# A change to a kernel

A Trainium2 kernel in raw Bass. Each change is traced through the code before it is run; then its result is given, and at the end why.

## The inputs

The reference program's inputs, by name, type and shape:

~~~text
L0_attn_x: float32 [4, 1024, 128]
L0_attn_ln_w: float32 [128]
L0_attn_ln_b: float32 [128]
L0_attn_W_in: float32 [128, 512]
L0_attn_conv_w: float32 [256, 1, 4]
L0_attn_conv_b: float32 [256]
L0_attn_W_xproj: float32 [256, 136]
L0_attn_W_dt: float32 [8, 256]
L0_attn_b_dt: float32 [256]
L0_attn_A_log: float32 [256, 64]
L0_attn_D: float32 [256]
L0_attn_W_out: float32 [256, 128]
L0_ffn_wqkv: float32 [2, 128, 1536]
L0_ffn_q_scale: float32 [2, 64]
L0_ffn_k_scale: float32 [2, 64]
L0_ffn_wo: float32 [2, 512, 128]
L0_ffn_ln_g: float32 [2, 128]
L0_ffn_ln_b: float32 [2, 128]
L0_ffn_w1: float32 [2, 128, 682]
L0_ffn_b1: float32 [2, 682]
L0_ffn_w2: float32 [2, 341, 128]
L0_ffn_b2: float32 [2, 128]
L0_c: float32 [4, 128]
L0_wmod: float32 [128, 768]
~~~

## The kernel

This version passes the check below. Parts that the changes do not touch are left out, as marked.

~~~python
from contextlib import ExitStack
import numpy as np
import concourse.bass as bass
from concourse import mybir
F32 = mybir.dt.float32
BF16 = mybir.dt.bfloat16
ALU = mybir.AluOpType
ACT = mybir.ActivationFunctionType
AX = mybir.AxisListType.X
P = 128
NB = 4
L = 1024
BANK = 512
NC2 = L // BANK
D = 128
HALVES = 2
DI = HALVES * P
NS = 64
TAPS = 4
RANK = D // 16
GRP = 32
# ... lines 22 to 25 left out
WIN = 64
NW = L // WIN
PAIRS = HEADS // 2
INNER = HEADS * DH
HID = int(D * 4 * 2 / 3)
FB = 3
FROWS = [min(P, HID - P * f) for f in range(FB)]
TOK = L // P
BLOCKS = 2 * PAIRS
STEPS = NC2 * BLOCKS
# ... lines 36 to 41 stand in the diff
EXP = "exp_and_others"
LOG = "natural_log"
LN2 = float(np.log(2.0))
NORM_SHIFT = 20
LN_SLACK = 2e-7
class Steps:
    def __init__(self, eng, sem):
        self.eng, self.sem, self.base, self.k, self.outer = eng, sem, 0, 0, []
    def done(self, inst):
        inst.then_inc(self.sem, 1)
        self.k += 1
    def wait(self):
        self.eng.wait_ge(self.sem, self.base + self.k)
    def enter(self, var, per):
        self.outer.append((self.base, self.k, per))
        self.base, self.k = self.base + self.k + var * per, 0
    def leave(self, times):
# ... lines 59 to 76 stand in the diff
        def sem(name):
            return ctx.enter_context(nc.semaphore(name))
        ps = ctx.enter_context(nc.psum_tensor("ps", [P, 8, BANK], F32))
# ... lines 80 to 86 stand in the diff
        lnC = sb("lnC", [P, L])
        mod = sb("mod", [P, 6, NB])
        gate = sb("gate", [P, 2, NB])
        gtmp = sb("gtmp", [P, 2, 2, NB])
        silu_c = sb("silu_c", [P, NB])
        vec_s = sb("vec_s", [P, sum(VECS.values())])
        at, col = {}, 0
# ... lines 94 to 97 left out
        epsv = sb("epsv", [P, 4])
# ... lines 99 to 108 left out
        select = carve(GRP * P // 2).bitcast(BF16).rearrange("p (a n) -> p a n", a=GRP)
# ... lines 110 to 119 left out
        hres = carve(L)
        xn = carve(L + TAPS - 1)
        xT = carve3(NB, L)
        wmod_s = hC[0].rearrange("p a n -> p (a n)")[:, 0:6 * D]
# ... lines 124 to 140 left out
        heads = carve3(BLOCKS, 3 * GRP)
        unhead = carve(BLOCKS * P // 2).bitcast(BF16).rearrange("p (a n) -> p a n", a=BLOCKS)
        mask = carve3(2, 2 * WIN)
# ... lines 144 to 161 left out
        nparts = carve(BANK // 2).bitcast(BF16)
        smax = carve3(2, QUAD)
        ssum = carve3(2, QUAD)
        srec = carve3(2, QUAD)
# ... lines 166 to 185 stand in the diff
                       (w_x, W_xproj.rearrange("(m p) n -> p m n", p=P)),
                       (w_dt[0:RANK], W_dt),
                       (w_out, W_out.rearrange("(m p) n -> p m n", p=P))]
        phase_loads = [(heads, k_heads), (mask, k_mask)]
        def attn_loads(l):
            return [(w_qkv, wqkv[l]), (tables, k_tables)]
        def ffn_loads(l):
            full = (FB - 1) * P
# ... lines 194 to 198 left out
        def passed(eng):
            eng.sem_inc(s["marks"], 1)
        def table(act, name):
            passed(act)
            act.preload_act_table_set(name)
        block = ctx.enter_context(nc.Block())
        N_LN_MAMBA = 3
        @block.sync
        def _(sp):
            for dst, src in mod_loads:
                sp.dma_start(dst, src).then_inc(s["mod_in"], 16)
            for b in range(NB):
                sp.dma_start(xT[:, b, :], x[:, b, :]).then_inc(s["x_in"], 16)
            for dst, src in mamba_loads:
                sp.dma_start(dst, src).then_inc(s["mamba_in"], 16)
# ... lines 214 to 220 stand in the diff
            for l in range(LAYERS):
                if l:
                    sp.wait_ge(s["ss_ps"], STEPS * NB * l + 2)
                    sp.wait_ge(s["halves_ok"], STEPS * NB * l + 2)
                    sp.wait_ge(s["v_ps"], NW * NB * l)
                for dst, src in attn_loads(l):
                    sp.dma_start(dst, src).then_inc(s["attn_in"], 16)
                if l:
                    sp.wait_ge(s["f_out"], NC2 * NB * l + 1)
                for dst, src in ffn_loads(l):
                    sp.dma_start(dst, src).then_inc(s["ffn_in"], 16)
            sp.wait_ge(s["attn_ok"], NC2 * LAYERS * NB)
            sp.dma_start(xend, x1_dram).then_inc(s["x1_back"], 16)
            for b in range(NB):
                sp.wait_ge(s["end_ok"], b + 1)
                sp.dma_start(out[:, b, :], xend[:, b, :]).then_inc(s["stored"], 16)
# ... lines 237 to 251 stand in the diff
            for j in range(6):
                mm = pe.matmul(ps[:, 7, j * NB:(j + 1) * NB], wmod_s[:, j * D:(j + 1) * D], silu_c[:],
                               start=True, stop=True)
            mm.then_inc(s["mod_ps"], 1)
            pe.wait_ge(s["x_in"], 16 * NB)
            for name in ("y_acc", "ss_ps", "pt_ps", "o_ps"):
                pe.sem_inc(s[name], 2)
# ... lines 259 to 269 stand in the diff
                            mm = pe.matmul(ps[:, 2 * m + ch, :], w_taps[:, k, m * P:(m + 1) * P],
                                           xn[:, ch * BANK + k:ch * BANK + k + BANK],
                                           start=(k == 0), stop=(k == TAPS - 1))
                    mm.then_inc(s["xc_ps"], 1)
                for m in range(HALVES):
                    for ch in range(NC2):
                        o = ch * BANK + TAPS - 1
                        mm = pe.matmul(ps[:, 4 + 2 * m + ch, :], w_in[:, DI + m * P:DI + (m + 1) * P],
                                       xn[:, o:o + BANK], start=True, stop=True)
                    mm.then_inc(s["z_ps"], 1)
                pe.wait_ge(s["u_ok"], HALVES * b + HALVES)
                for ch in range(NC2):
                    for m in range(HALVES):
                        mm = pe.matmul(ps[0:RANK, ch, :], w_x[:, m, 0:RANK], chunk(u[:, m, :], ch),
                                       start=(m == 0), stop=(m == HALVES - 1))
                mm.then_inc(s["dtr_ps"], 1)
                def spread(g, first):
                    for ch in range(NC2):
                        for m in range(HALVES):
                            mm = pe.matmul(ps[0:3 * GRP, first + ch, :],
# ... lines 290 to 292 left out
                def dt_proj(m, first):
                    for ch in range(NC2):
                        mm = pe.matmul(ps[:, first + ch, :], w_dt[0:RANK, m * P:(m + 1) * P],
# ... lines 296 to 312 left out
                def spread_b(n, par, G):
                    pe.wait_ge(s["dbu_ok"], G + 1)
                    for ch in range(NC2):
                        mm = pe.matmul(ps[:, 4 + ch, :], select[0:3 * GRP, n, :],
                                       bcs[0:3 * GRP, par, ch * BANK:(ch + 1) * BANK], start=True, stop=True)
                    mm.then_inc(s["b_ps"], 1)
                def spread_c(n, par, G):
                    pe.wait_ge(s["c_ok"], G + 1)
                    for ch in range(NC2):
                        mm = pe.matmul(ps[:, 6 + ch, :], select[0:3 * GRP, n, :],
                                       bcs[0:3 * GRP, 2 + par, ch * BANK:(ch + 1) * BANK], start=True, stop=True)
                    mm.then_inc(s["c_ps"], 1)
                def sum_states(par, G):
                    pe.wait_ge(s["hc_ok"], G + 3)
                    for m in range(HALVES):
                        for ch in range(NC2):
                            mm = pe.matmul(ps[:, 2 * m + ch, :], ident[:], chunk(hC[par][:, m, :], ch),
# ... lines 330 to 348 left out
                for ch in range(NC2):
                    for m in range(HALVES):
                        mm = pe.matmul(ps[:, 4 + ch, :], w_out[:, m, :], chunk(zs[:, m, :], ch),
# ... lines 352 to 373 left out
            def inverse(I, f):
                ch, j = f // BLOCKS, f % BLOCKS
                pe.wait_ge(s["norm_ok"], NC2 * I + ch + 1)
                pe.wait_ge(s["qk_ok"], STEPS * I + f + 1)
                pe.matmul(ps[:, 5, :], unhead[0:3 * GRP, j, :], nparts[0:3 * GRP, :],
                          start=True, stop=True).then_inc(s["inv_ps"], 1)
            def scores(I, g):
                quad, hp = g // PAIRS, g % PAIRS
                ch = quad * QUAD // CQ
                pe.wait_ge(s["masked"], GROUPS * I + g + 1)
                pe.wait_ge(s["qk_ok"], STEPS * I + ch * BLOCKS + 2 * hp + 3)
                for i in range(QUAD):
                    w = quad * QUAD + i
                    mm = pe.matmul(ps[:, g % 2, i * P:(i + 1) * P], qbd[:, hp, w, :],
                                   kT[:, hp, w * WIN:(w + 2) * WIN], start=True, stop=True)
                mm.then_inc(s["sim_ps"], 1)
            def turn(I, g):
# ... lines 391 to 393 left out
                for i in range(QUAD):
                    mm = pe.transpose(ps[:, 2 + g % 2, i * P:(i + 1) * P], pr[:, g % 2, i * P:(i + 1) * P],
                                      ident[:])
                mm.then_inc(s["pt_ps"], 1)
            def weigh(I, g):
# ... lines 399 to 402 left out
                for i in range(QUAD):
                    mm = pe.matmul(ps[:, 4, i * P:(i + 1) * P], vtok[:, quad * QUAD + i, hp * P:(hp + 1) * P],
                                   pT[:, g % 2, i * P:(i + 1) * P], start=True, stop=True)
                mm.then_inc(s["o_ps"], 1)
            def out_proj(I, ch, bank):
                pe.wait_ge(s["o_ok"], GROUPS * I + (ch + 1) * GROUPS // NC2 + 1)
                for hp in range(PAIRS):
                    mm = pe.matmul(ps[:, bank, :], w_o[:, hp, :], oT[:, hp, :],
                                   start=(hp == 0), stop=(hp == PAIRS - 1))
                mm.then_inc(s["wo_ps"], 1)
            def ffn_piece(J, step):
                if step not in FFN_AT:
# ... lines 415 to 430 stand in the diff
                    if f:
                        pe.wait_ge(s["av_ok"], FB * K + f)
                        pe.wait_ge(s["g_ok"], FB * K + f)
                    elif ch:
                        pe.wait_ge(s["f_out"], K + 1)
                    pe.matmul(ps[0:rows, 6, :], w_1[:, o:o + rows], fin, start=True, stop=True)
                    pe.matmul(ps[0:rows, 7, :], w_1[:, HID + o:HID + o + rows], fin,
                              start=True, stop=True).then_inc(s["ag_ps"], 1)
# ... lines 439 to 445 stand in the diff
                    mm.then_inc(s["w2_ps"], 1)
            def body(I, J):
                pe.wait_ge(s["hs_ok"], I + 1)
                pe.wait_ge(s["pt_ok"], GROUPS * I + 2)
                for st in range(STEPS + 1):
# ... lines 451 to 457 stand in the diff
                            pe.wait_ge(s["attn_ok"], NC2 * J + 2)
                        inverse(I, 2 * (st - min(INV_AT)))
                    if st < NW:
                        values(I, st)
                    if st >= 1:
                        norms(I, st - 1)
# ... lines 464 to 484 stand in the diff
                pe.wait_ge(s["ffn_in"], 16 * N_FFN * (l + 1))
                body(l * NB, None)
                passed(pe)
# ... lines 488 to 494 stand in the diff
        @block.scalar
# ... lines 496 to 509 stand in the diff
            act.wait_ge(s["mamba_in"], 16 * len(mamba_loads))
            table(act, EXP)
            own.done(act.activation(A, A, ACT.Exp))
            own.wait()
# ... lines 514 to 520 stand in the diff
                layer_norm(b * N_LN_MAMBA + 1)
                for m in range(HALVES):
                    act.wait_ge(s["xc_ps"], HALVES * b + m + 1)
                    act.activation(u[:, m, :], banks(2 * m), ACT.Silu, bias=at["conv_b"][:, m:m + 1]).then_inc(s["u_ok"], 1)
                for m in range(HALVES):
                    act.wait_ge(s["z_ps"], HALVES * b + m + 1)
                    act.activation(zs[:, m, :], banks(4 + 2 * m), ACT.Silu).then_inc(s["zs_ok"], 1)
# ... lines 528 to 535 left out
                def softplus(m):
                    act.wait_ge(s["dt_ps"], HALVES * b + m + 1)
                    own.done(act.activation(spX[:, m, :], banks(4 * m), ACT.Identity, bias=at["b_dt"][:, m:m + 1]))
                    own.wait()
# ... lines 540 to 567 left out
            def squares(I, st):
# ... lines 569 to 575 left out
            def norm_piece(I, ch, k):
                K = NC2 * I + ch
                rows = slice(0, 3 * GRP)
                if k == 0:
# ... lines 580 to 583 left out
                    act.activation(nlog[rows, :], ps[rows, 4, :], ACT.Ln, scale=float(2 ** NORM_SHIFT),
                                   bias=epsv[rows, 2:3]).then_inc(s["norm_log"], 1)
                    table(act, EXP)
                    act.wait_ge(s["norm_log"], K + 1)
                    act.activation(ninv[rows, :], nlog[rows, :], ACT.Exp, scale=-0.5,
                                   bias=epsv[rows, 3:4]).then_inc(s["norm_exp"], 1)
# ... lines 590 to 608 left out
            def heads_out(I, g):
                quad, hp = g // PAIRS, g % PAIRS
                act.wait_ge(s["o_ps"], GROUPS * I + g + 3)
                if g == GROUPS // NC2:
                    act.wait_ge(s["wo_ps"], NC2 * I + 1)
# ... lines 614 to 619 left out
            def ffn_piece(l, J, step):
                if step in GELU_AT:
                    K = NC2 * J + GELU_AT[step]
                    act.wait_ge(s["g_ok"], FB * K + FB)
                    table(act, GELU)
                    act.activation(gbuf, gbuf, ACT.Gelu).then_inc(s["gelu_ok"], 1)
                    table(act, EXP)
                if step not in FFN_AT:
# ... lines 628 to 648 stand in the diff
                act.wait_ge(s["o_ps"], GROUPS * I + 2)
                for st in range(STEPS + 1):
                    if st < STEPS:
                        squares(I, st)
# ... lines 653 to 672 left out
            with act.Fori(0, LAYERS) as l:
# ... lines 674 to 676 left out
                    body(l, l * NB + b, l * NB + b - 1)
                for step in range(GROUPS):
                    ffn_piece(l, l * NB + NB - 1, step)
# ... lines 680 to 696 stand in the diff
            for par in range(2):
                dve.memset(dA[par][:, :, 0:1], 0.0)
            dve.memset(xn[:, 0:TAPS - 1], 0.0).then_inc(s["consts_ok"], 1)
            dve.wait_ge(s["mod_ps"], 1)
            dve.tensor_copy(mod[:].rearrange("p a b -> p (a b)"), ps[:, 7, 0:6 * NB]).then_inc(s["mod_sb"], 1)
            dve.wait_ge(s["mod_sb"], 1)
            for j in range(2):
# ... lines 704 to 706 left out
                own.wait()
                own.done(dve.tensor_tensor(gtmp[:, j, 0, :], gtmp[:, j, 0, :], g, ALU.max))
                own.done(dve.tensor_scalar(gtmp[:, j, 1, :], g, 0.0, 2.0, ALU.is_ge, ALU.mult))
                own.wait()
                own.done(dve.tensor_scalar(gtmp[:, j, 0, :], gtmp[:, j, 0, :], 0.25, None, ALU.max))
                own.wait()
                own.done(dve.scalar_tensor_tensor(gate[:, j, :], gtmp[:, j, 1, :], -1.0, gtmp[:, j, 0, :],
                                                  ALU.add, ALU.mult))
            own.wait()
            dve.wait_ge(s["mamba_in"], 16 * len(mamba_loads))
            dve.wait_ge(s["mod_in"], 16 * len(mod_loads))
# ... lines 718 to 720 left out
            for m in range(HALVES):
                for r in range(3):
                    dve.tensor_copy(w_bc[:, m, :, r, :],
                                    w_x[:, m, RANK:].rearrange("p (g n) -> p g n", n=GRP))
                own.done(dve.tensor_scalar(diagD[:, m, :], ident[:], at["D"][:, m:m + 1], None, ALU.mult))
# ... lines 726 to 738 stand in the diff
                    dve.wait_ge(s["bc_hi"], NG * b + g + 1)
                    dve.tensor_tensor(r1[0:3 * GRP, g % 2, :], banks([2, 4, 6, 2][g], rows=slice(0, 3 * GRP)),
                                      bcs[0:3 * GRP, g, :], ALU.subtract).then_inc(s["bc_r1"], 1)
                    dve.wait_ge(s["bc_mid"], NG * b + g + 1)
                    dve.tensor_tensor(bcs[2 * GRP:3 * GRP, g, :], r1[2 * GRP:3 * GRP, g % 2, :],
                                      bcs[2 * GRP:3 * GRP, g, :], ALU.subtract).then_inc(s["bc_ok"], 1)
# ... lines 745 to 748 left out
                own.wait()
                own.done(dve.tensor_tensor(spT, spT, spY, ALU.mult))
                own.wait()
                own.done(dve.scalar_tensor_tensor(spT, spT, -0.5, spY, ALU.add, ALU.mult))
                own.wait()
                own.done(dve.scalar_tensor_tensor(spT, spT, 1.0, spY, ALU.add, ALU.mult))
                own.wait()
                own.done(dve.scalar_tensor_tensor(spT, spL, -LN_SLACK, spT, ALU.add, ALU.max))
                own.wait()
# ... lines 758 to 785 left out
                dve.tensor_tensor(zs, ps[:, 0:4, :].rearrange("p (a c) n -> p a (c n)", a=HALVES), zs, ALU.mult)\
                    .then_inc(s["gated"], 1)
                dve.wait_ge(s["mix_ps"], b + 1)
                own.done(dve.tensor_tensor(lnA[:], banks(4), hres, ALU.add))
# ... lines 790 to 803 stand in the diff
            dve.memset(gbuf, 0.0)
            def shift_to(dst, b):
                dve.tensor_copy(dst[0:DH, :], hf[0:DH, b, :])
                return dve.tensor_copy(dst[DH:P, 1:L], hf[DH:P, b, 0:L - 1])
            def halves(I, st):
# ... lines 809 to 811 left out
                cols = slice(ch * BANK, (ch + 1) * BANK)
# ... lines 813 to 817 left out
            def norm_piece(I, ch, k):
                K = NC2 * I + ch
                rows = slice(0, 3 * GRP)
                if k == 0:
                    dve.wait_ge(s["norm_exp"], K + 1)
# ... lines 823 to 832 left out
            def scaled(I, f):
                ch, j = f // BLOCKS, f % BLOCKS
                hp, n = j // 2, STEPS * I + f
                dve.wait_ge(s["inv_ps"], n + 1)
                dve.wait_ge(s["raw_ok"], n + 3)
                if j % 2:
                    kk = kT[:, hp, WIN + ch * BANK:WIN + (ch + 1) * BANK]
                    dve.tensor_tensor(kk, kk, ps[:, 5, :], ALU.mult).then_inc(s["qk_ok"], 1)
                else:
                    for h in range(2):
                        rows = slice(h * DH, (h + 1) * DH)
                        win = "p (w i) -> p w i"
                        tt = dve.tensor_tensor(qbd[rows, hp, ch * CQ:(ch + 1) * CQ, h * WIN:(h + 1) * WIN],
                                               qraw[ch][rows, hp, :].rearrange(win, i=WIN),
                                               ps[rows, 5, :].rearrange(win, i=WIN), ALU.mult)
                    tt.then_inc(s["qk_ok"], 1)
# ... lines 849 to 868 left out
            def row_sum(I, g):
                dve.wait_ge(s["exp_ok"], GROUPS * I + g + 3)
                dve.tensor_reduce(ssum[:, g % 2, :], ex[:, g % 2, :].rearrange("p (w j) -> p w j", j=P),
                                  AX, ALU.add).then_inc(s["sum_ok"], 1)
# ... lines 873 to 877 left out
            def attn_add(I, b, ch, bank):
                cols = slice(ch * BANK, (ch + 1) * BANK)
                dve.wait_ge(s["wo_ps"], NC2 * I + ch + 1)
                dve.tensor_tensor(hf[:, b, cols], hf[:, b, cols], ps[:, bank, :], ALU.add).then_inc(s["attn_ok"], 1)
            def close(J, b):
                attn_add(J, b, 1, 5)
                dve.wait_ge(s["attn_ok"], NC2 * J + 2)
                passed(dve)
                dve.memset(fs[DH:P, 0:1], 0.0)
                shift_to(fs, b).then_inc(s["fs_ok"], 1)
            def ffn_piece(l, J, b, step):
                ll = bass.ds(l, 1)
                if step not in FFN_AT:
# ... lines 891 to 905 stand in the diff
                    dve.wait_ge(s["ag_ps"], FB * K + f + 1)
                    dve.tensor_scalar(abuf[0:rows, f * BANK:(f + 1) * BANK], ps[0:rows, 6, :],
                                      b1s[0:rows, ll, 0, f], None, ALU.add).then_inc(s["av_ok"], 1)
                if what == "w2":
                    cols = slice(ch * BANK, (ch + 1) * BANK)
                    dve.wait_ge(s["w2_ps"], K + 1)
                    dve.scalar_tensor_tensor(hf[:, b, cols], ps[:, 6, :], at["b2"][:, ll], hf[:, b, cols],
                                             ALU.add, ALU.add).then_inc(s["f_out"], 1)
            def body(l, b, I, J):
                dve.wait_ge(s["f_out"], NC2 * NB * l + 1)
# ... lines 916 to 919 left out
                dve.wait_ge(s["prob_ok"], GROUPS * I + 2)
# ... lines 921 to 930 left out
                dve.wait_ge(s["raw_ok"], STEPS * (I + 1) + 2)
                for g in range(GROUPS + 3):
# ... lines 933 to 937 left out
                    if g < GROUPS:
                        shift_in(I, g)
                    if 1 <= g <= GROUPS:
# ... lines 941 to 952 stand in the diff
                for t in range(4):
                    dve.tensor_scalar(tables[:, t, :], tables[:, t, :], qv[:, bass.ds(l, 1), t], None, ALU.mult)\
# ... lines 955 to 960 left out
                J = l * NB + NB - 1
# ... lines 962 to 964 left out
            dve.wait_ge(s["f_out"], NC2 * LAYERS * NB + 1)
            dve.wait_ge(s["x1_back"], 16)
            for b in range(NB):
                dve.scalar_tensor_tensor(xend[:, b, :], hf[:, b, :], gate[:, 1, b:b + 1], xend[:, b, :],
# ... lines 969 to 977 stand in the diff
                        pool.wait_ge(s["h_ok"], G + 3)
                        pool.wait_ge(s["c_ok"], G + 2)
# ... lines 980 to 989 stand in the diff
                ch, j = st // BLOCKS, st % BLOCKS
                hp, n = j // 2, STEPS * I + st
                dst = kT[:, hp, WIN + ch * BANK:WIN + (ch + 1) * BANK] if j % 2 else qraw[ch][:, hp, :]
                pool.wait_ge(s["halves_ok"], n + 3)
                pool.tensor_tensor(dst, qcos[:, st % 2, :], qsin[:, st % 2, :], ALU.add).then_inc(s["raw_ok"], 1)
            def probs(I, g):
                n = GROUPS * I + g
                pool.wait_ge(s["rsum_ok"], n + 1)
                pool.wait_ge(s["pt_ps"], n + 1)
                pool.tensor_tensor(pr[:, g % 2, :].rearrange("p (w j) -> p w j", j=P),
# ... lines 1000 to 1005 stand in the diff
                    for f in {0: (0,), 1: (1, 2)}.get(step - at_step, ()):
                        pool.wait_ge(s["gelu_ok"], K + 1)
                        pool.wait_ge(s["av_ok"], FB * K + FB)
                        rows, cols = FROWS[f], slice(f * BANK, (f + 1) * BANK)
                        tt = pool.tensor_tensor(abuf[0:rows, cols], abuf[0:rows, cols], gbuf[0:rows, cols], ALU.mult)
                        if f == FB - 1:
                            tt.then_inc(s["ff_ok"], 1)
            def body(I, J):
# ... lines 1014 to 1019 stand in the diff
            with pool.Fori(0, LAYERS) as l:
                pool.wait_ge(s["attn_in"], 16 * N_ATTN * (l + 1))
                passed(pool)
# ... lines 1023 to 1025 left out
                    pool.tensor_copy(r4[:, :, a, :], w4[:, :, 1 - a, :]).then_inc(s["weights_ok"], 1)
                body(l * NB, None)
                passed(pool)
# ... lines 1029 to 1034 stand in the diff
def packed_vectors(a):
    half = DH // 2
    qk = []
# ... lines 1038 to 1045 left out
    named = {"ln_w": a["L0_attn_ln_w"], "ln_b": a["L0_attn_ln_b"], "c": a["L0_c"], "conv_b": a["L0_attn_conv_b"],
             "b_dt": a["L0_attn_b_dt"], "D": a["L0_attn_D"], "qk": np.stack(qk), "ln_g": a["L0_ffn_ln_g"],
             "ln_b2": a["L0_ffn_ln_b"], "b2": a["L0_ffn_b2"], "b1": b1}
# ... lines 1049 to 1055 stand in the diff
            for r in range(3):
                heads[h * DH:(h + 1) * DH, j, r * GRP + 2 * j + h] = 1.0
    spread = np.ascontiguousarray(heads.transpose(2, 1, 0))
    select = np.zeros((3 * GRP, GRP, P), np.float32)
# ... lines 1060 to 1063 left out
    own = np.where(j <= i, np.float32(0), no)
    prev = np.where(j >= i, np.float32(0), no)
    mask = np.stack([np.concatenate([prev, own], 1), np.concatenate([np.full_like(own, no), own], 1)], 1)
    mask = np.concatenate([mask, mask], 0).astype(np.float32)
# ... lines 1068 to 1072 left out
    power = (t - L // 2) / np.float32(WIN // 2)
    scale = base[None, :] ** power[:, None]
    angle, scale = (np.concatenate([a, a], 1).T for a in (angle, scale))
    sign = np.where(np.arange(DH) < DH // 2, -1.0, 1.0).astype(np.float32)[:, None]
# ... lines 1077 to 1083 stand in the diff
    from concourse.bass_utils import run_bass_kernel_spmd
    nc = bacc.Bacc("TRN2", target_bir_lowering=False, num_devices=1)
    a = {n: np.asarray(v) for n, v in inputs.items()}
    arrays = {"x": np.ascontiguousarray(a["L0_attn_x"].transpose(2, 0, 1)), "vecs": packed_vectors(a)}
# ... lines 1088 to 1097 left out
~~~

## The check

Each version is built for the chip and then run in the instruction-level simulator with its race detector on. The run must end, and the outputs must be finite and agree with the reference within bounds. A version can fail by a data race, a semaphore race, a deadlock, NaN or inf, wrong values, a read of memory that it has not written, or a refusal by the build. The simulator fills memory that was never written with NaN and refuses most reads of bytes that still belong to an earlier tile.

## Change 1, to the kernel above

~~~diff
--- before.py
+++ after.py
@@ -36,6 +36,7 @@
 QUAD = 4
 GROUPS = PAIRS * NW // QUAD
 CQ = NW // NC2
+TILES = BANK // P
 LAG = 3
 EPS = 1e-5
 GELU = "gelu_and_others"
@@ -59,18 +60,18 @@
         base, k, per = self.outer.pop()
         assert self.k == per, (self.k, per)
         self.base, self.k = base, k + per * times
-FFN_AT = {0: ("mean", 0, 0), 1: ("var", 0, 0), 2: ("ag", 0, 0), 3: ("ag", 0, 1), 4: ("ag", 0, 2),
-          5: ("mean", 1, 0), 6: ("var", 1, 0), 7: ("w2", 0, 0),
-          8: ("ag", 1, 0), 9: ("ag", 1, 1), 10: ("ag", 1, 2), 13: ("w2", 1, 0)}
-GELU_AT = {5: 0, 11: 1}
-WO_AT = 12
+FFN_AT = {0: ("dev", 0, 0), 1: ("var", 0, 0), 2: ("norm", 0, 0), 3: ("ag", 0, 0), 4: ("ag", 0, 1),
+          5: ("ag", 0, 2), 6: ("dev", 1, 0), 7: ("var", 1, 0), 8: ("norm", 1, 0), 9: ("w2", 0, 0),
+          10: ("ag", 1, 0), 11: ("ag", 1, 1), 12: ("ag", 1, 2), 15: ("w2", 1, 0)}
+GELU_AT = {6: 0, 13: 1}
+WO_AT = 11
 NORM_AT = (8, 10, 11)
 INV_AT = (13, 14, 15, 16)
-FINAL_AT = 3
+FINAL_AT = {3: (0,), 4: (1, 2), 5: (3,), 6: (4,), 7: (5,), 8: (6,), 9: (7,)}
 VECS = {"ln_w": 1, "ln_b": 1, "c": NB, "conv_b": HALVES, "b_dt": HALVES, "D": HALVES, "qk": 4 * LAYERS,
         "ln_g": LAYERS, "ln_b2": LAYERS, "b2": LAYERS, "b1": 2 * FB * LAYERS}
 def adaln_block(nc, x, vecs, W_in, conv_w, W_xproj, W_dt, A_log, W_out, wqkv, wo, w1, w2, wmod,
-                k_ident, k_ones, k_heads, k_spread, k_select, k_mask, k_tables, out):
+                k_ident, k_centre, k_heads, k_spread, k_select, k_mask, k_tables, out):
     with ExitStack() as ctx:
         def sb(name, shape, dt=F32):
             return ctx.enter_context(nc.sbuf_tensor(name, shape, dt))
@@ -80,7 +81,11 @@
         def banks(first, n=NC2, rows=slice(0, P)):
             return ps[rows, first:first + n, :].rearrange("p a b -> p (a b)")
         ident = sb("ident", [P, P])
-        mean_w = sb("mean_w", [P, P])
+        centre = sb("centre", [P, P])
+        mean_col = sb("mean_col", [P, 1])
+        ln_var = sb("ln_var", [P, NC2, TILES])
+        rstd = sb("rstd", [P, NC2, TILES])
+        minus_half = sb("minus_half", [P, 1])
         hf = sb("hf", [P, NB, L])
         lnA = sb("lnA", [P, L])
         lnB = sb("lnB", [P, L])
@@ -166,20 +171,20 @@
         xend = qbd.rearrange("p a w n -> p (a w n)")[:, 0:NB * L].rearrange("p (b n) -> p b n", b=NB)
         fs = lnA
         fdev, fsq = lnB[:, 0:BANK], lnB[:, BANK:]
-        frstd, fin = lnC[:, 0:BANK], lnC[:, BANK:]
+        fnorm, fin = lnC[:, 0:BANK], lnC[:, BANK:]
         x1_dram = nc.dram_tensor("x1_parked", (P, NB, L), F32, kind="Internal").ap()
         names = """consts_in mod_in mamba_in select_in silu_c mod_ps mod_sb consts_ok prep_ok a_ok
-            x_in ln_mean ln_dev ln_sq ln_var ln_rstd hres_ok xn_ok xc_ps z_ps u_ok zs_ok
+            x_in ln_dev ln_sq ln_var_ps ln_eps ln_rstd ln_bc hres_ok xn_ok xc_ps z_ps u_ok zs_ok
             dtr_ps dtr_ok bc_ps bc_hi bc_r1 bc_mid bc_ok dt_ps sp_ok du_ok
             b_ps dbu_ok c_ps c_ok da_ok h_ok hc_ok y_acc gated mix_ps x1_ok batch_ok
             attn_in ffn_in weights_ok hs_ok v_ps v_ok qk_ps sq_ok ss_ps halves_ok raw_ok
             norm_log norm_exp norm_min norm_hi norm_rest norm_mid norm_ok inv_ps qk_ok
             sim_ps masked max_ok shifted exp_ok sum_ok rsum_ok prob_ok pt_ps pt_ok o_ps o_ok wo_ps attn_ok fs_ok
-            f_mean f_dev f_sq f_var f_log f_rstd f_norm f_in ag_ps av_ok g_ok gelu_ok ff_ok w2_ps f_out
+            f_dev f_sq f_kept f_var f_eps f_rstd f_bc f_norm f_in ag_ps av_ok g_ok gelu_ok ff_ok w2_ps f_out
             parked x1_back end_ok stored
-            vec_step act_step marks""".split()
+            vec_step act_step pool_step marks""".split()
         s = {n: sem(n) for n in names}
-        mod_loads = [(vec_s[:], vecs), (wmod_s, wmod), (mean_w[:], k_ones), (ident[:], k_ident)]
+        mod_loads = [(vec_s[:], vecs), (wmod_s, wmod), (centre[:], k_centre), (ident[:], k_ident)]
         mamba_loads = [(w_in, W_in),
                        (convw, conv_w.rearrange("d o k -> o (d k)").broadcast_to([P, DI * TAPS])),
                        (A, A_log.rearrange("(m p) n -> p m n", p=P)),
@@ -214,7 +219,7 @@
             for b in range(NB):
                 sp.wait_ge(s["x1_ok"], b + 1)
                 sp.dma_start(x1_dram[:, b, :], xT[:, b, :]).then_inc(s["parked"], 16)
-            sp.wait_ge(s["batch_ok"], NB + 1)
+            sp.wait_ge(s["batch_ok"], NC2 * NB + 1)
             sp.wait_ge(s["parked"], 16 * NB)
             for dst, src in phase_loads:
                 sp.dma_start(dst, src).then_inc(s["consts_in"], 16)
@@ -237,15 +242,28 @@
             sp.wait_ge(s["stored"], 16 * NB)
         @block.tensor
         def _(pe):
-            def layer_norm(src, q):
+            def variances(bank, squares, t0):
+                for t in range(TILES):
+                    mm = pe.matmul(ps[:, bank, t:t + 1], squares[:, t0 + t * P:t0 + (t + 1) * P], mean_col[:],
+                                   start=True, stop=True)
+                return mm
+            def on_all_rows(bank, ch):
+                for t in range(TILES):
+                    mm = pe.matmul(ps[:, bank, t * P:(t + 1) * P], rstd[:, ch, t:t + 1].broadcast_to([P, P]),
+                                   ident[:], start=True, stop=True)
+                return mm
+            def layer_norm(src, q, ready=None):
                 for ch in range(NC2):
-                    mm = pe.matmul(ps[:, 6 + ch, :], mean_w[:], src(ch), start=True, stop=True)
-                mm.then_inc(s["ln_mean"], 1)
-                pe.wait_ge(s["ln_sq"], q + 1)
+                    if ready is not None:
+                        pe.wait_ge(s["hres_ok"], ready + ch)
+                    pe.matmul(ps[:, 4 + ch, :], centre[:], src(ch), start=True, stop=True)\
+                        .then_inc(s["ln_dev"], 1)
                 for ch in range(NC2):
-                    mm = pe.matmul(ps[:, 6 + ch, :], mean_w[:], lnB[:, ch * BANK:(ch + 1) * BANK],
-                                   start=True, stop=True)
-                mm.then_inc(s["ln_var"], 1)
+                    pe.wait_ge(s["ln_sq"], NC2 * q + ch + 1)
+                    variances(6 + ch, lnB, ch * BANK).then_inc(s["ln_var_ps"], 1)
+                for ch in range(NC2):
+                    pe.wait_ge(s["ln_rstd"], NC2 * q + ch + 1)
+                    on_all_rows(6 + ch, ch).then_inc(s["ln_bc"], 1)
             def chunk(ap, ch):
                 return ap[:, ch * BANK:(ch + 1) * BANK]
             pe.wait_ge(s["silu_c"], 1)
@@ -259,11 +277,10 @@
             pe.wait_ge(s["select_in"], 16)
             pe.wait_ge(s["prep_ok"], 1)
             with pe.Fori(0, NB) as b:
-                pe.wait_ge(s["batch_ok"], b + 1)
+                pe.wait_ge(s["batch_ok"], NC2 * b + 1)
                 layer_norm(lambda ch: xT[:, b, ch * BANK:(ch + 1) * BANK], b * N_LN_MAMBA)
-                pe.wait_ge(s["hres_ok"], b + 1)
-                layer_norm(lambda ch: chunk(hres, ch), b * N_LN_MAMBA + 1)
-                pe.wait_ge(s["xn_ok"], b + 1)
+                layer_norm(lambda ch: chunk(hres, ch), b * N_LN_MAMBA + 1, NC2 * b + 1)
+                pe.wait_ge(s["xn_ok"], NC2 * (b + 1))
                 for m in range(HALVES):
                     for ch in range(NC2):
                         for k in range(TAPS):
@@ -415,16 +432,19 @@
                     return
                 what, ch, f = FFN_AT[step]
                 K = NC2 * J + ch
-                if what == "mean":
+                if what == "dev":
                     pe.wait_ge(s["fs_ok"], J + 1)
                     if ch:
                         pe.wait_ge(s["av_ok"], FB * K)
-                    pe.matmul(ps[:, 6, :], mean_w[:], chunk(fs, ch), start=True, stop=True).then_inc(s["f_mean"], 1)
+                    pe.matmul(ps[:, 6, :], centre[:], chunk(fs, ch), start=True, stop=True).then_inc(s["f_dev"], 1)
                 if what == "var":
                     if ch:
                         pe.wait_ge(s["g_ok"], FB * K)
                     pe.wait_ge(s["f_sq"], K + 1)
-                    pe.matmul(ps[:, 7, :], mean_w[:], fsq, start=True, stop=True).then_inc(s["f_var"], 1)
+                    variances(7, fsq, 0).then_inc(s["f_var"], 1)
+                if what == "norm":
+                    pe.wait_ge(s["f_rstd"], K + 1)
+                    on_all_rows(7, ch).then_inc(s["f_bc"], 1)
                 if what == "ag":
                     rows, o = FROWS[f], f * P
                     pe.wait_ge(s["f_in"], K + 1)
@@ -439,7 +459,7 @@
                 if what == "w2":
                     pe.wait_ge(s["ff_ok"], K + 2)
                     if not ch:
-                        pe.wait_ge(s["f_dev"], K + 2)
+                        pe.wait_ge(s["f_in"], K + 2)
                     for f, rows in enumerate(FROWS):
                         mm = pe.matmul(ps[:, 6, :], w_2[0:rows, f, :], abuf[0:rows, f * BANK:(f + 1) * BANK],
                                        start=(f == 0), stop=(f == FB - 1))
@@ -451,7 +471,7 @@
                     if st < STEPS:
                         project(I, st)
                     if st == 1 and J is not None:
-                        pe.wait_ge(s["qk_ok"], STEPS * I + 1)
+                        pe.wait_ge(s["attn_ok"], NC2 * J + 1)
                         out_proj(J, 1, 5)
                     if st in INV_AT:
                         if st == min(INV_AT) and J is not None:
@@ -464,21 +484,23 @@
                     if st in INV_AT:
                         inverse(I, 2 * (st - min(INV_AT)) + 1)
                 pe.wait_ge(s["v_ok"], NW * (I + 1) + 2)
+                scores(I, 0)
                 for g in range(GROUPS + 3):
-                    if g < GROUPS:
-                        scores(I, g)
-                    if J is not None:
-                        ffn_piece(J, g)
+                    for j in FINAL_AT.get(g, ())[:1]:
+                        inverse(I, BLOCKS + j)
+                    if g + 1 < GROUPS:
+                        scores(I, g + 1)
                     if g == WO_AT:
-                        if J is not None:
-                            pe.wait_ge(s["g_ok"], FB * NC2 * (J + 1))
-                        out_proj(I, 0, 7)
-                    if FINAL_AT <= g < FINAL_AT + BLOCKS:
-                        inverse(I, BLOCKS + g - FINAL_AT)
+                        pe.wait_ge(s["qk_ok"], STEPS * (I + 1) + 1)
+                        out_proj(I, 0, 5)
                     if 2 <= g < GROUPS + 2:
                         turn(I, g - 2)
                     if g >= 3:
                         weigh(I, g - 3)
+                    for j in FINAL_AT.get(g, ())[1:]:
+                        inverse(I, BLOCKS + j)
+                    if J is not None:
+                        ffn_piece(J, g)
             pe.wait_ge(s["select_in"], 32)
             with pe.Fori(0, LAYERS) as l:
                 pe.wait_ge(s["weights_ok"], 6 * l + 6)
@@ -488,7 +510,7 @@
                 with pe.Fori(1, NB) as b:
                     body(l * NB + b, l * NB + b - 1)
                 J = l * NB + NB - 1
-                pe.wait_ge(s["qk_ok"], STEPS * (J + 1) + 1)
+                pe.wait_ge(s["attn_ok"], NC2 * J + 1)
                 out_proj(J, 1, 5)
                 for step in range(GROUPS):
                     ffn_piece(J, step)
@@ -496,14 +518,14 @@
         def _(act):
             own = Steps(act, s["act_step"])
             def layer_norm(q):
-                act.wait_ge(s["ln_dev"], q + 1)
-                act.activation(lnB[:], lnA[:], ACT.Square).then_inc(s["ln_sq"], 1)
-                act.wait_ge(s["ln_var"], q + 1)
-                table(act, LOG)
-                own.done(act.activation(lnC[:], banks(6), ACT.Ln, bias=epsv[:, 0:1]))
-                table(act, EXP)
-                own.wait()
-                act.activation(lnC[:], lnC[:], ACT.Exp, scale=-0.5).then_inc(s["ln_rstd"], 1)
+                for ch in range(NC2):
+                    act.wait_ge(s["ln_dev"], NC2 * q + ch + 1)
+                    act.activation(lnB[:, ch * BANK:(ch + 1) * BANK], ps[:, 4 + ch, :], ACT.Square)\
+                        .then_inc(s["ln_sq"], 1)
+                for ch in range(NC2):
+                    act.wait_ge(s["ln_var_ps"], NC2 * q + ch + 1)
+                    act.activation(ln_var[:, ch, :], ps[:, 6 + ch, 0:TILES], ACT.Identity, bias=epsv[:, 0:1])\
+                        .then_inc(s["ln_eps"], 1)
             act.sem_inc(s["c_ok"], 1)
             act.wait_ge(s["mod_in"], 16 * len(mod_loads))
             act.activation(silu_c[:], at["c"], ACT.Silu).then_inc(s["silu_c"], 1)
@@ -514,7 +536,7 @@
             act.mul(A, A, -1.0).then_inc(s["a_ok"], 1)
             act.wait_ge(s["consts_ok"], 1)
             act.wait_ge(s["a_ok"], 1)
-            PER_BATCH = N_LN_MAMBA + 3 * HALVES
+            PER_BATCH = 3 * HALVES
             with act.Fori(0, NB) as b:
                 own.enter(b, PER_BATCH)
                 layer_norm(b * N_LN_MAMBA)
@@ -628,21 +650,19 @@
                     return
                 what, ch, f = FFN_AT[step]
                 K = NC2 * J + ch
-                if what == "mean":
+                if what == "dev":
                     act.wait_ge(s["f_dev"], K + 1)
-                    act.activation(fsq, fdev, ACT.Square).then_inc(s["f_sq"], 1)
+                    act.activation(fsq, ps[:, 6, :], ACT.Square).then_inc(s["f_sq"], 1)
                 if what == "var":
                     act.wait_ge(s["f_var"], K + 1)
-                    table(act, LOG)
-                    act.activation(frstd, ps[:, 7, :], ACT.Ln, bias=epsv[:, 0:1]).then_inc(s["f_log"], 1)
-                    table(act, EXP)
-                    act.wait_ge(s["f_log"], K + 1)
-                    act.activation(frstd, frstd, ACT.Exp, scale=-0.5).then_inc(s["f_rstd"], 1)
+                    act.activation(ln_var[:, ch, :], ps[:, 7, 0:TILES], ACT.Identity, bias=epsv[:, 0:1])\
+                        .then_inc(s["f_eps"], 1)
                 if what == "ag":
                     rows = FROWS[f]
                     act.wait_ge(s["ag_ps"], FB * K + f + 1)
                     if f == 0:
                         act.wait_ge(s["ff_ok"], K + 1)
+                    passed(act)
                     act.activation(gbuf[0:rows, f * BANK:(f + 1) * BANK], ps[0:rows, 7, :], ACT.Identity,
                                    bias=b1s[0:rows, bass.ds(l, 1), 1, f]).then_inc(s["g_ok"], 1)
             def body(l, I, J):
@@ -680,17 +700,24 @@
         @block.vector
         def _(dve):
             own = Steps(dve, s["vec_step"])
-            def layer_norm(src, dst, scale, shift, q, inc):
-                dve.wait_ge(s["ln_mean"], q + 1)
-                dve.tensor_tensor(lnA[:], src, banks(6), ALU.subtract).then_inc(s["ln_dev"], 1)
-                dve.wait_ge(s["ln_rstd"], q + 1)
-                own.done(dve.tensor_tensor(lnA[:], lnA[:], lnC[:], ALU.mult))
+            def layer_norm(dst, scale, shift, q, inc):
+                for ch in range(NC2):
+                    dve.wait_ge(s["ln_dev"], NC2 * q + ch + 1)
+                    dve.wait_ge(s["ln_sq"], NC2 * q + ch + 1)
+                    own.done(dve.tensor_copy(lnA[:, ch * BANK:(ch + 1) * BANK], ps[:, 4 + ch, :]))
                 own.wait()
-                dve.tensor_scalar(dst, lnA[:], scale, shift, ALU.mult, ALU.add).then_inc(s[inc], 1)
+                for ch in range(NC2):
+                    cols = slice(ch * BANK, (ch + 1) * BANK)
+                    dve.wait_ge(s["ln_bc"], NC2 * q + ch + 1)
+                    own.done(dve.tensor_tensor(lnA[:, cols], lnA[:, cols], ps[:, 6 + ch, :], ALU.mult))
+                    own.wait()
+                    dve.tensor_scalar(dst[:, cols], lnA[:, cols], scale, shift, ALU.mult, ALU.add)\
+                        .then_inc(s[inc], 1)
             dve.sem_inc(s["batch_ok"], 1)
             dve.sem_inc(s["dbu_ok"], 1)
             dve.sem_inc(s["h_ok"], 2)
             dve.memset(epsv[:, 0:1], EPS)
+            dve.memset(mean_col[:], 1.0 / P)
             dve.memset(epsv[:, 1:2], 1.0)
             dve.memset(epsv[:, 2:3], 2.0 ** -63)
             dve.memset(epsv[:, 3:4], NORM_SHIFT / 2 * LN2)
@@ -726,13 +753,12 @@
             own.wait()
             dve.sem_inc(s["prep_ok"], 1)
             dve.wait_ge(s["x_in"], 16 * NB)
-            PER_BATCH = N_LN_MAMBA + 6 + 1
+            PER_BATCH = N_LN_MAMBA * NC2 * 2 + 6 + 1
             with dve.Fori(0, NB) as b:
                 own.enter(b, PER_BATCH)
                 bb = bass.ds(b, 1)
-                layer_norm(xT[:, b, :], hres, mod[:, 1, bb], mod[:, 0, bb], b * N_LN_MAMBA, "hres_ok")
-                dve.wait_ge(s["hres_ok"], b + 1)
-                layer_norm(hres, xn[:, TAPS - 1:], at["ln_w"], at["ln_b"], b * N_LN_MAMBA + 1, "xn_ok")
+                layer_norm(hres, mod[:, 1, bb], mod[:, 0, bb], b * N_LN_MAMBA, "hres_ok")
+                layer_norm(xn[:, TAPS - 1:], at["ln_w"], at["ln_b"], b * N_LN_MAMBA + 1, "xn_ok")
                 dve.wait_ge(s["dtr_ps"], b + 1)
                 dve.tensor_copy(dtr, banks(0, rows=slice(0, RANK))).then_inc(s["dtr_ok"], 1)
                 def rest(g):
@@ -790,14 +816,13 @@
                 own.wait()
                 dve.scalar_tensor_tensor(xT[:, b, :], lnA[:], gate[:, 0, bb], xT[:, b, :], ALU.mult, ALU.add)\
                     .then_inc(s["x1_ok"], 1)
-                dve.wait_ge(s["x1_ok"], b + 1)
-                layer_norm(xT[:, b, :], hf[:, b, :], mod[:, 4, bb], mod[:, 3, bb], b * N_LN_MAMBA + 2, "batch_ok")
+                layer_norm(hf[:, b, :], mod[:, 4, bb], mod[:, 3, bb], b * N_LN_MAMBA + 2, "batch_ok")
                 own.leave(NB)
             for name in ("masked", "halves_ok", "shifted"):
                 dve.sem_inc(s[name], 2)
             for name in ("qk_ok", "f_out"):
                 dve.sem_inc(s[name], 1)
-            dve.wait_ge(s["batch_ok"], NB + 1)
+            dve.wait_ge(s["batch_ok"], NC2 * NB + 1)
             dve.wait_ge(s["parked"], 16 * NB)
             dve.memset(kT[:, :, 0:WIN], 0.0)
             dve.memset(qbd, 0.0)
@@ -891,15 +916,15 @@
                     return
                 what, ch, f = FFN_AT[step]
                 K = NC2 * J + ch
-                if what == "mean":
-                    dve.wait_ge(s["f_mean"], K + 1)
-                    dve.tensor_tensor(fdev, fs[:, ch * BANK:(ch + 1) * BANK], ps[:, 6, :], ALU.subtract)\
-                        .then_inc(s["f_dev"], 1)
-                if what == "var":
-                    dve.wait_ge(s["f_rstd"], K + 1)
-                    dve.tensor_tensor(fdev, fdev, frstd, ALU.mult).then_inc(s["f_norm"], 1)
+                if what == "dev":
+                    dve.wait_ge(s["f_sq"], K + 1)
+                    dve.tensor_copy(fdev, ps[:, 6, :]).then_inc(s["f_kept"], 1)
+                if what == "norm":
+                    dve.wait_ge(s["f_kept"], K + 1)
+                    dve.wait_ge(s["f_bc"], K + 1)
+                    dve.tensor_tensor(fnorm, fdev, ps[:, 7, :], ALU.mult).then_inc(s["f_norm"], 1)
                     dve.wait_ge(s["f_norm"], K + 1)
-                    dve.tensor_scalar(fin, fdev, at["ln_g"][:, ll], at["ln_b2"][:, ll], ALU.mult, ALU.add)\
+                    dve.tensor_scalar(fin, fnorm, at["ln_g"][:, ll], at["ln_b2"][:, ll], ALU.mult, ALU.add)\
                         .then_inc(s["f_in"], 1)
                 if what == "ag":
                     rows = FROWS[f]
@@ -941,12 +966,12 @@
                         row_rec(I, g - 1)
                     if g < 3:
                         norm_piece(I, 1, g)
-                    if FINAL_AT <= g < FINAL_AT + BLOCKS:
-                        scaled(I, BLOCKS + g - FINAL_AT)
+                    for j in FINAL_AT.get(g, ()):
+                        scaled(I, BLOCKS + j)
                     if J is not None:
                         ffn_piece(l, J, b - 1, g)
                     if g == WO_AT:
-                        attn_add(I, b, 0, 7)
+                        attn_add(I, b, 0, 5)
             with dve.Fori(0, LAYERS) as l:
                 dve.wait_ge(s["attn_in"], 16 * N_ATTN * (l + 1))
                 dve.wait_ge(s["consts_in"], 16 * len(phase_loads))
@@ -969,9 +994,21 @@
                                          ALU.mult, ALU.add).then_inc(s["end_ok"], 1)
         @block.gpsimd
         def _(pool):
+            def inverse_root(ch, var_ready, n, done):
+                pool.wait_ge(s[var_ready], n)
+                pool.tensor_tensor(rstd[:, ch, :], ln_var[:, ch, :], minus_half[:, 0:1].broadcast_to([P, TILES]),
+                                   ALU.pow).then_inc(s[done], 1)
+            def layer_norm(q):
+                for ch in range(NC2):
+                    inverse_root(ch, "ln_eps", NC2 * q + ch + 1, "ln_rstd")
             pool.sem_inc(s["hc_ok"], 2)
+            pool.memset(minus_half[:], -0.5).then_inc(s["pool_step"], 1)
+            pool.wait_ge(s["pool_step"], 1)
             pool.dma_start(select[0:3 * GRP], k_select).then_inc(s["select_in"], 16)
             with pool.Fori(0, NB) as b:
+                layer_norm(b * N_LN_MAMBA)
+                layer_norm(b * N_LN_MAMBA + 1)
+                passed(pool)
                 with pool.Fori(0, GRP) as i:
                     for par in range(2):
                         G = b * NS + 2 * i + par
@@ -980,10 +1017,11 @@
                         pool.wait_ge(s["y_acc"], G + 1)
                         pool.tensor_tensor(hC[par], hst[par], Csb[par].unsqueeze(1).broadcast_to([P, HALVES, L]),
                                            ALU.mult).then_inc(s["hc_ok"], 1)
+                layer_norm(b * N_LN_MAMBA + 2)
             pool.sem_inc(s["raw_ok"], 2)
             pool.sem_inc(s["prob_ok"], 2)
             pool.sem_inc(s["ff_ok"], 1)
-            pool.wait_ge(s["batch_ok"], NB + 1)
+            pool.wait_ge(s["batch_ok"], NC2 * NB + 1)
             pool.wait_ge(s["parked"], 16 * NB)
             pool.dma_start(unhead[0:3 * GRP], k_spread).then_inc(s["select_in"], 16)
             def raw(I, st):
@@ -1000,6 +1038,10 @@
                                    ex[:, g % 2, :].rearrange("p (w j) -> p w j", j=P),
                                    srec[:, g % 2, :].unsqueeze(2).broadcast_to([P, QUAD, P]),
                                    ALU.mult).then_inc(s["prob_ok"], 1)
+            def ffn_norm(J, step):
+                if step in FFN_AT and FFN_AT[step][0] == "var":
+                    ch = FFN_AT[step][1]
+                    inverse_root(ch, "f_eps", NC2 * J + ch + 1, "f_rstd")
             def ffn_piece(J, step):
                 for at_step, ch in GELU_AT.items():
                     K = NC2 * J + ch
@@ -1014,6 +1056,8 @@
                 for st in range(STEPS):
                     raw(I, st)
                 for g in range(GROUPS):
+                    if J is not None:
+                        ffn_norm(J, g)
                     probs(I, g)
                     if J is not None:
                         ffn_piece(J, g)
@@ -1029,6 +1073,7 @@
                 with pool.Fori(1, NB) as b:
                     body(l * NB + b, l * NB + b - 1)
                 for step in range(GROUPS):
+                    ffn_norm(l * NB + NB - 1, step)
                     ffn_piece(l * NB + NB - 1, step)
 def columns(v):
     return np.ascontiguousarray(v.reshape(-1, P).T)
@@ -1049,7 +1094,7 @@
     return np.concatenate([columns(named[n]) for n in VECS], 1)
 def constants():
     ident = np.eye(P, dtype=np.float32)
-    ones = np.full((P, P), 1.0 / P, np.float32)
+    centre = ident - np.float32(1.0 / P)
     heads = np.zeros((P, BLOCKS, 3 * GRP), np.float32)
     for j in range(BLOCKS):
         for h in range(2):
@@ -1077,7 +1122,7 @@
     cos, sin = np.cos(angle), np.sin(angle) * sign
     tables = np.stack([cos * scale * 8, sin * scale * 8, cos / scale, sin / scale], 1)
     tables = np.concatenate([tables, tables], 0).astype(np.float32)
-    return {"k_ident": ident, "k_ones": ones, "k_heads": heads, "k_spread": spread, "k_select": select, "k_mask": mask,
+    return {"k_ident": ident, "k_centre": centre, "k_heads": heads, "k_spread": spread, "k_select": select, "k_mask": mask,
             "k_tables": tables}
 def kernel(**inputs):
     import concourse.bacc as bacc
~~~

### Trace

1. Hunks in order.
   - Schedules: `TILES` = 4; new `FFN_AT`, `GELU_AT` {6, 13}, `WO_AT` 11, `FINAL_AT` a dict.
   - SBUF: `mean_w` becomes `centre`; `mean_col`, `ln_var`, `rstd`, `minus_half` are new; `frstd` becomes `fnorm`.
   - Semaphores: `ln_*` and `f_*` renamed, `pool_step` added; `batch_ok`, `hres_ok`, `xn_ok` now count chunks.
   - PE: `variances` and `on_all_rows`; layer norm uses banks 4 to 7; FFN pieces on banks 6, 7; `out_proj(I, 0, 5)`; `scores` one group ahead; FFN moved to the end of each g.
   - ACT: Square from PSUM, Identity with eps; no Ln/Exp there; `PER_BATCH` = 3*HALVES.
   - DVE: copies of the deviation, products with banks 6 and 7; new `PER_BATCH`.
   - Pool: `ALU.pow` for the inverse root.
   - Constants: `centre = ident - 1/P`.

2. Arithmetic. `centre` is symmetric, so its product is x minus the column mean. `variances` uses squares [128, 128 tokens] as stationary and `mean_col` [128, 1] as moving: tokens land on partitions, one column per tile. `on_all_rows` gives sum over k of rstd[k]*ident[k, n] = rstd[n] on every row, which matches the deviation's layout. Four `start=True` matmuls share a bank, but the Trainium skill's PSUM page says `first_mm` clears bits and not data, and nothing accumulates across them. Values agree with the old formula.

3. First writers. `mean_col` is a DVE memset before the DVE work that ends in `prep_ok`; PE waits `prep_ok` 1 before its loop, and DVE is strict FIFO. `centre` and `ident` are in `mod_loads`, and PE's `silu_c` wait follows ACT's `mod_in` wait. `minus_half` is written by Pool and closed by `pool.wait_ge(s["pool_step"], 1)`. ACT's `epsv` read follows `consts_ok`. All are defined before use.

4. Legality. Pool touches only SBUF (`ln_var`, `minus_half`, `rstd`); PSUM is read by ACT and DVE only. Each DVE product has one PSUM input. The Trainium skill does not say whether Pool's tensor_tensor takes `pow`, nor whether a stationary operand may have a zero step. The first is the main residual doubt for a build refusal; no printed line rules out either one. New SBUF is about 72 bytes per partition; the total cannot be formed from the printed lines.

5. Mamba counts. `batch_ok` starts at 1; batch b waits 2b+1, and each third norm adds 2: 1, 3, 5, 7, final 9 = NC2*NB+1. `hres_ok`: batch 0 waits 1 then 2, batch 3 waits 7 then 8. `xn_ok` waits 2(b+1). DVE steps: four per norm, 12, plus 7 = `PER_BATCH` 19. ACT loses one per norm and keeps 6. Consistent.

6. Do banks 4 and 5 collide in the norms? Norm 2 writes bank 4 after `hres_ok` 2b+1. That increment follows DVE's two copies (`own.wait()`), and each copy waited `ln_sq`, so ACT's read is over too. z's matmuls write banks 4 to 7 after `xn_ok` 2(b+1), past every norm read. Norm 3's PE call is left out; its DVE side reads bank 4 of the mix before `x1_ok`. Next batch: closed by `batch_ok`. Banks 6/7: variance read by ACT, then `ln_eps`, Pool, `ln_rstd`, and only then does PE overwrite.

7. Reuse of `ln_var` and `rstd`. For q+1, ACT writes `ln_var` after `ln_var_ps`, issued by PE after it waited `ln_rstd` of q, so Pool has read. Pool writes `rstd` after `ln_eps`, which follows PE's variance matmul, itself after the former broadcast; the Trainium skill states that matmuls complete in program order. In the norms ACT's Square overwrites lnB only after `ln_dev` of q+1, behind the old variance matmuls. Ordered.

8. Removed waits `hres_ok` and `x1_ok` on DVE: could the copy overwrite lnA too early? It waits `ln_dev` of the next norm; for norm 2 that comes after PE's `hres_ok` wait. For norm 3 the source wait is in unprinted PE lines.

9. FFN banks. `INV_AT` up to 16 fits 16 steps: BLOCKS 8, GROUPS 16. Bank 6: dev(0) read by ACT, then DVE after `f_sq`; ag at 3 waits `f_in`, after `f_kept`. dev(1) at 6 waits `av_ok` 3K. w2(0) at 9 waits `f_in` K+2, so chunk 1's reads of bank 6 are over. ag(1) at 10 waits `f_out` K+1. Bank 7: var(1) waits `g_ok` 3K; `on_all_rows` waits `f_rstd`; ag waits `f_in`. var(0) of the next J: the preceding w2(1) waited `ff_ok`, which follows gelu and `g_ok`. No bank conflict appears.

10. FFN buffers. `fin` of chunk 1 is written after `f_bc`, which PE issues after the ag(0) matmuls. `abuf` of chunk 1 waits `ag_ps` at 10, behind w2(0) at 9. `gbuf` waits `ff_ok` K+1: for K=2J+1 that is 2J+2, met by Pool's step 7. w2(1) at 15 needs Pool's step 14, inside range(16).

11. Bank 5. `out_proj(I, 0, 5)` waits `qk_ok` 16(I+1)+1, with a start of 1: every `scaled` done. Next body's `out_proj(J, 1, 5)` waits `attn_ok` 2J+1, chunk 0 added; the inverses there wait 2J+2. Dropping the old `g_ok` wait is harmless since bank 7 is no longer the target.

12. Early scores. scores(n) waits `masked` 16I+n+1, start 2, so group n-2 is masked: two banks, correct. scores(8) at g=7 needs j 0, 1 (DVE g 3, 4); scores(11) at g=10 needs j 6, 7 (g 8, 9). DVE at g=9 handles group 9, whose scores come at PE g=8. No cycle.

13. Cycle through the moved FFN? At g=4 DVE's second `scaled` needs inverse j=2, after PE's turn(2) and weigh(1). turn(2) needs Pool's probs(2), which needs `row_rec` at DVE g=3. Pool's `ffn_norm` at 1 and 7 precedes probs(1) and probs(7); PE's var at 7 follows turn(5), needing probs(5). Norm at 8 needs Pool's step 7. At g=11, out_proj precedes weigh(8) and ffn(11), so `heads_out` of group 8 gets `wo_ps`. The order of exp, heads and FFN in ACT's loop is left out; the printed dependencies always point backwards.

14. ACT table state: Square and Identity replace Ln/Exp in the norms, and the Trainium skill says that cheap functions appear in every set. The FFN gelu restores EXP.

15. Weighing: no printed line fails. The riskiest new access is bank 5 shared by inverse and `out_proj` at g=11, closed by `pe.wait_ge(s["qk_ok"], STEPS * (I + 1) + 1)`. Residual risks are `pow` legality and ACT's unseen loop order. The forecast is that the version passes.

Verdict before the run: it passes the check (chance of passing: 73 in 100).

### Result

The version passed the check.

## Why change 1 passed

A near version deadlocked:

~~~text
DeadlockException: Deadlock detected!
simulate(): machine quiescent with 21 timeline(s) still parked — deadlock:
  Core 0: DVE waits for PE, PE waits for DVE.
  The program has branches, so an instruction said to be still to come may never run.
  Core 0: DVE is stuck at I-3347 (EventSemaphore, just before kernel.py:863): inv_ps (Sem163) is 15 and must be >= 16. PE I-576 (Matmult, kernel.py:395) adds 1 on each pass of its loop, and PE is stuck in that loop at I-812; 31 more instructions would add to it.
[cut]
~~~

From that version to this one:

~~~diff
--- before.py
+++ after.py
@@ -68,5 +68,5 @@
 NORM_AT = (8, 10, 11)
 INV_AT = (13, 14, 15, 16)
-FINAL_AT = 3
+FINAL_AT = {3: (0,), 4: (1, 2), 5: (3,), 6: (4,), 7: (5,), 8: (6,), 9: (7,)}
 VECS = {"ln_w": 1, "ln_b": 1, "c": NB, "conv_b": HALVES, "b_dt": HALVES, "D": HALVES, "qk": 4 * LAYERS,
         "ln_g": LAYERS, "ln_b2": LAYERS, "b2": LAYERS, "b1": 2 * FB * LAYERS}
@@ -487,4 +487,6 @@
                 scores(I, 0)
                 for g in range(GROUPS + 3):
+                    for j in FINAL_AT.get(g, ())[:1]:
+                        inverse(I, BLOCKS + j)
                     if g + 1 < GROUPS:
                         scores(I, g + 1)
@@ -492,10 +494,10 @@
                         pe.wait_ge(s["qk_ok"], STEPS * (I + 1) + 1)
                         out_proj(I, 0, 5)
-                    if FINAL_AT <= g < FINAL_AT + BLOCKS:
-                        inverse(I, BLOCKS + g - FINAL_AT)
                     if 2 <= g < GROUPS + 2:
                         turn(I, g - 2)
                     if g >= 3:
                         weigh(I, g - 3)
+                    for j in FINAL_AT.get(g, ())[1:]:
+                        inverse(I, BLOCKS + j)
                     if J is not None:
                         ffn_piece(J, g)
@@ -965,6 +967,6 @@
                     if g < 3:
                         norm_piece(I, 1, g)
-                    if FINAL_AT <= g < FINAL_AT + BLOCKS:
-                        scaled(I, BLOCKS + g - FINAL_AT)
+                    for j in FINAL_AT.get(g, ()):
+                        scaled(I, BLOCKS + j)
                     if J is not None:
                         ffn_piece(l, J, b - 1, g)
~~~

Scores now run one group ahead, so the tightest place is `scores(I, 11)` on PE at g=10. It has quad 2, hp 3, ch 1 and waits `qk_ok` for 16I+8+6+3 = 16I+17. With the start of 1, that means all 16 scalings of the body, up to f=15 (j=7).

Here `9: (7,)` puts `inverse(I, 15)` at the top of g=9, and DVE scales it in its g=9. The earlier inverses also precede their scores: `scores(I, 10)` at g=9 needs only j up to 5, issued at g=7.

The near version issued j=7 at g=10, after `scores(I, g + 1)`. So `scores(I, 11)` waited for scaling 15, scaling 15 waited in DVE for `inv_ps`, and the inverse that raises it stood behind those scores in PE's stream. The message shows this for I=0: `inv_ps` is 15 and must be at least 16. That PE's I-812 is the `qk_ok` wait of those scores is likely; the message does not name it.

The kernel before the change issued `scores(I, g)` at g=11, after the inverse of g=10, which protected it. The rule comes from the code: an in-order stream must not wait on a result whose producer it has yet to issue.

The trace in hindsight. The forecast was right, and step 12 decided it: "scores(11) at g=10 needs j 6, 7 (g 8, 9)" is the check that the near version fails, at j=7 alone: there j=6 came at g=9, still ahead of those scores. Step 15 named bank 5 as the riskiest place instead; the near fault is the scores-before-inverse order.

Step 9 has a slip: "INV_AT up to 16 fits 16 steps". The loop is `range(STEPS + 1)`, 17 trips, 0 to 16, and st=16 is the last.

The pass settles, for build and simulator, step 4's doubts on `pow` and on the zero-step stationary operand; neither is settled for a chip. Steps 6, 8 and 13 rest partly on left-out lines: PE's third-norm call, ACT's loop and the body of `turn`.

To carry over. When work in one engine's in-order stream is moved a trip earlier, recompute for every trip which result it waits on, and check that the instruction starting that result is already issued ahead of the wait in the same stream.
